# A change to a kernel

A Trainium2 kernel in Tile. Each change is traced through the code before it is run; then its result is given, and at the end why.

## The inputs

The reference program's inputs, by name, type and shape:

~~~text
x: float32 [4, 64, 256, 256]
L0_conv_z: float32 [1, 256, 33]
L0_conv_Xw1: float32 [33, 64]
L0_conv_Xb1: float32 [64]
L0_conv_Xw2: float32 [64, 64]
L0_conv_Xb2: float32 [64]
L0_conv_Xw3: float32 [64, 64]
L0_conv_Xb3: float32 [64]
L0_conv_Xwo: float32 [64, 64]
L0_conv_Xfreq: float32 [1, 64]
L0_conv_Yw1: float32 [33, 64]
L0_conv_Yb1: float32 [64]
L0_conv_Yw2: float32 [64, 64]
L0_conv_Yb2: float32 [64]
L0_conv_Yw3: float32 [64, 64]
L0_conv_Yb3: float32 [64]
L0_conv_Ywo: float32 [64, 64]
L0_conv_Yfreq: float32 [1, 64]
L0_conv_bias: float32 [64]
~~~

## The kernel

This version passes the check below.

~~~python
import math
from contextlib import ExitStack
import concourse.bass as bass
import concourse.tile as tile
from concourse import mybir
from concourse.masks import make_identity
from concourse._compat import with_exitstack
F32 = mybir.dt.float32
AF = mybir.ActivationFunctionType
ALU = mybir.AluOpType
AX = mybir.AxisListType
NB, C, L = 4, 64, 256
P, H2 = 128, 2
EMB, ORDER = 33, 64
PIX = L * L
CG = 8
STEP = 9
NJ = 29
NSAMP = (NB * PIX + STEP - 1) // STEP
EPS = 0.01
N_ITER = 5
GW = P + L
FP = 4096
TP1 = 6.28125
TP2 = 0.001934051513671875
TP3 = 2.0 * math.pi - TP1 - TP2
MAGIC = 12582912.0
@with_exitstack
def conv_whiten_kernel(ctx: ExitStack, tc: tile.TileContext, a: dict, out: bass.AP):
    nc = tc.nc
    x = a["x"]
    const = ctx.enter_context(tc.tile_pool(name="const", bufs=1))
    big = ctx.enter_context(tc.tile_pool(name="big", bufs=3))
    tpool = ctx.enter_context(tc.tile_pool(name="tpool", bufs=2))
    o1pool = ctx.enter_context(tc.tile_pool(name="o1pool", bufs=3))
    ns = ctx.enter_context(tc.tile_pool(name="ns", bufs=2))
    dram = ctx.enter_context(tc.tile_pool(name="dram", bufs=1, space=bass.MemoryType.DRAM))
    psA = ctx.enter_context(tc.tile_pool(name="psA", bufs=3, space=bass.MemoryType.PSUM))
    psB = ctx.enter_context(tc.tile_pool(name="psB", bufs=3, space=bass.MemoryType.PSUM))
    psC = ctx.enter_context(tc.tile_pool(name="psC", bufs=1, space=bass.MemoryType.PSUM))
    y_d = [dram.tile([C, PIX], F32, tag=f"y{n}", name=f"y_d{n}") for n in range(NB)]
    g_d = dram.tile([P, GW], F32, tag="g", name="g_d")
    scratch = big.tile([P, 16, L], F32, tag="out", name="scratch")
    zT = scratch[0:EMB, 0, :]
    nc.sync.dma_start(out=zT, in_=a["zT"])
    w1 = const.tile([EMB, 2 * ORDER], F32, tag="w1", name="w1")
    wbd = [const.tile([P, P], F32, tag=f"wbd{i}", name=f"wbd{i}") for i in range(3)]
    bcol = [const.tile([P, 1], F32, tag=f"bcol{i}", name=f"bcol{i}") for i in range(3)]
    freq = const.tile([P, 1], F32, tag="freq", name="freq")
    for w in wbd:
        nc.gpsimd.memset(w, 0.0)
    for i, f in enumerate("XY"):
        half = slice(i * ORDER, (i + 1) * ORDER)
        nc.sync.dma_start(out=w1[:, half], in_=a[f + "w1"])
        for w, name in zip(wbd, ("w2", "w3", "wo")):
            nc.scalar.dma_start(out=w[half, half], in_=a[f + name])
        for b, name in zip(bcol, ("b1", "b2", "b3")):
            nc.sync.dma_start(out=b[half, :], in_=a[f + name].rearrange("(p o) -> p o", o=1))
        nc.sync.dma_start(out=freq[half, :], in_=a[f + "freq"].rearrange("o p -> p o"))
    decay = scratch[:, 1, :]
    nc.scalar.dma_start(out=decay, in_=a["decay"])
    mask = const.tile([P, NB, H2, STEP], F32, tag="mask", name="mask")
    nc.scalar.dma_start(out=mask, in_=a["mask"])
    bias = const.tile([P, C], F32, tag="bias", name="bias")
    nc.scalar.dma_start(out=bias, in_=a["bias"].partition_broadcast(P))
    def load_x(g, n):
        t = big.tile([P, CG, H2, L], F32, tag="in", name=f"x_{g}_{n}")
        nc.sync.dma_start(
            out=t.rearrange("p c b w -> p (c b) w"),
            in_=x[n, g * CG : (g + 1) * CG].rearrange("c (b p) w -> p (c b) w", p=P),
        )
        return t
    steps = [(g, n) for g in range(C // CG) for n in range(NB)]
    loaded = {s: load_x(*s) for s in steps[:2]}
    ident = const.tile([P, P], F32, tag="ident", name="ident")
    make_identity(nc, ident)
    ones = const.tile([P, P], F32, tag="ones", name="ones")
    nc.gpsimd.memset(ones, 1.0)
    samp = const.tile([P, NB, H2, NJ, C + 1], F32, tag="samp", name="samp")
    nc.gpsimd.memset(samp[:, :, :, :, C : C + 1], 1.0)
    h, wt = zT, w1
    for i in range(3):
        pm = psA.tile([P, H2, L], F32, tag="psA", name=f"pm{i}")
        nc.tensor.matmul(pm[:, 0, :], lhsT=wt, rhs=h, start=True, stop=True)
        arg, k, nxt = (scratch[:, 2 + 3 * i + u, :] for u in range(3))
        nc.vector.tensor_scalar(arg, pm[:, 0, :], bcol[i], freq, ALU.add, ALU.mult)
        nc.vector.tensor_scalar(k, arg, 1.0 / (2.0 * math.pi), MAGIC, ALU.mult, ALU.add)
        nc.vector.tensor_scalar(k, k, MAGIC, None, ALU.subtract)
        for part in (TP1, TP2, TP3):
            nc.vector.scalar_tensor_tensor(arg, k, -part, arg, ALU.mult, ALU.add)
        nc.vector.tensor_scalar(arg, arg, 3.1415925, -3.1415925, ALU.min, ALU.max)
        nc.scalar.activation(nxt, arg, AF.Sin)
        h = nxt
        wt = wbd[i]
    pf = psA.tile([P, H2, L], F32, tag="psA", name="pf")
    nc.tensor.matmul(pf[:, 0, :], lhsT=wt, rhs=h, start=True, stop=True)
    taps = scratch[:, 11:13, :].rearrange("p a w -> p (a w)")[:, 0:GW]
    nc.gpsimd.memset(taps[:, L:GW], 0.0)
    nc.vector.tensor_tensor(taps[:, 0:L], pf[:, 0, :], decay, ALU.mult)
    nc.scalar.dma_start(out=g_d, in_=taps)
    def load_toeplitz(g):
        t = tpool.tile([P, 2, CG, L], F32, tag="toep", name=f"toep_{g}")
        for f in range(2):
            nc.sync.dma_start(
                out=t[:, f],
                in_=bass.AP(
                    tensor=g_d.tensor,
                    offset=g_d.offset + (f * C + g * CG) * GW,
                    ap=[[1, P], [GW, CG], [1, L]],
                ),
            )
        return t
    def toeplitz_product(ps, src, t):
        for m in range(H2):
            cols = slice(m * P, (m + 1) * P)
            nc.tensor.matmul(ps[:, m, :], lhsT=src[:, 0, cols], rhs=t[:, ::-1], start=True, stop=False)
            nc.tensor.matmul(
                ps[:, m, P:L], lhsT=src[:, 1, cols], rhs=t[:, : P - 1 : -1], start=False, stop=True
            )
    def pack_ops(g, n, yt):
        def op(b, s):
            nj = (L - s + STEP - 1) // STEP
            src = yt[:, :, b, s : s + STEP * (nj - 1) + 1 : STEP]
            dst = samp[:, n, b, 0:nj, g * CG : (g + 1) * CG].rearrange("p j c -> p c j")
            m = mask[:, n, b, s : s + 1]
            if s == 0:
                nc.vector.tensor_scalar(dst, src, m, None, ALU.mult)
            else:
                nc.vector.scalar_tensor_tensor(dst, src, m, dst, ALU.mult, ALU.add)
        return [(lambda b=b, s=s: op(b, s)) for b in range(H2) for s in range(STEP)]
    todo = []
    toep = {0: load_toeplitz(0)}
    pending = None
    def second(item):
        g, n, c, xt, yt, o1 = item
        p2 = psB.tile([P, H2, L], F32, tag="psB", name=f"p2_{g}_{n}_{c}")
        toeplitz_product(p2, o1, toep[g][:, 1, c, :])
        ch = g * CG + c
        nc.vector.scalar_tensor_tensor(
            yt[:, c], xt[:, c], bias[:, ch : ch + 1], p2, ALU.mult, ALU.add
        )
        for _ in range(3):
            if todo:
                todo.pop(0)()
        if c == CG - 1:
            nc.gpsimd.dma_start(
                out=y_d[n][g * CG : (g + 1) * CG, :].rearrange(
                    "c (b p w) -> p (c b) w", p=P, w=L
                ),
                in_=yt.rearrange("p c b w -> p (c b) w"),
            )
            todo.extend(pack_ops(g, n, yt))
    for i, (g, n) in enumerate(steps):
        if i + 2 < len(steps):
            loaded[steps[i + 2]] = load_x(*steps[i + 2])
        if n == 1 and g + 1 < C // CG:
            toep[g + 1] = load_toeplitz(g + 1)
        xt = loaded.pop((g, n))
        yt = big.tile([P, CG, H2, L], F32, tag="out", name=f"y_{g}_{n}")
        for c in range(CG):
            p1 = psA.tile([P, H2, L], F32, tag="psA", name=f"p1_{g}_{n}_{c}")
            toeplitz_product(p1, xt[:, c], toep[g][:, 0, c, :])
            o1 = o1pool.tile([P, H2, L], F32, tag="o1", name=f"o1_{g}_{n}_{c}")
            nc.scalar.copy(o1, p1)
            if pending is not None:
                second(pending)
            pending = (g, n, c, xt, yt, o1)
    second(pending)
    for f in todo:
        f()
    pieces = [(n, q) for n in range(NB) for q in range(PIX // 2 // FP)]
    def load_y(n, q):
        t = big.tile([P, FP], F32, tag="in", name=f"yi_{n}_{q}")
        for b in range(2):
            at = b * (PIX // 2) + q * FP
            nc.sync.dma_start(out=t[b * C : (b + 1) * C, :], in_=y_d[n][:, at : at + FP])
        return t
    loaded = {s: load_y(*s) for s in pieces[:2]}
    pc = psC.tile([C, C + 1], F32, tag="psC", name="pc")
    every = [(n, b, j) for n in range(NB) for b in range(H2) for j in range(NJ)]
    for i, (n, b, j) in enumerate(every):
        nc.tensor.matmul(
            pc,
            lhsT=samp[:, n, b, j, 0:C],
            rhs=samp[:, n, b, j, :],
            start=(i == 0),
            stop=(i == len(every) - 1),
        )
    cov = const.tile([C, C + 1], F32, tag="cov", name="cov")
    nc.vector.tensor_scalar(cov, pc, 1.0 / NSAMP, None, ALU.mult)
    twice = const.tile([C, 2, C], F32, tag="twice", name="twice")
    for b in range(2):
        nc.vector.tensor_copy(twice[:, b, :], ident[0:C, 0:C])
    pd = psC.tile([P, C + 1], F32, tag="psD", name="pd")
    nc.tensor.matmul(pd, lhsT=twice.rearrange("p b c -> p (b c)"), rhs=cov, start=True, stop=True)
    A = const.tile([P, P], F32, tag="A", name="A")
    nc.vector.tensor_scalar(A, ident, EPS, None, ALU.mult)
    mean = const.tile([P, 1], F32, tag="mean", name="mean")
    nc.vector.tensor_copy(mean, pd[:, C : C + 1])
    for b in range(2):
        half = slice(b * C, (b + 1) * C)
        nc.vector.tensor_tensor(A[half, half], pd[half, 0:C], A[half, half], ALU.add)
    def root(v, name):
        s0 = ns.tile([P, 1], F32, tag="s0", name=name + "_0")
        nc.scalar.activation(s0, v, AF.Sqrt)
        r = ns.tile([P, 1], F32, tag="rr", name=name + "_r")
        nc.vector.reciprocal(r, s0)
        s1 = ns.tile([P, 1], F32, tag="s1", name=name + "_1")
        nc.vector.scalar_tensor_tensor(s1, v, r, s0, ALU.mult, ALU.add)
        s2 = const.tile([P, 1], F32, tag=name, name=name)
        nc.vector.tensor_scalar(s2, s1, 0.5, None, ALU.mult)
        return s2
    sq = ns.tile([P, P], F32, tag="sq", name="sq")
    nc.vector.tensor_tensor(sq, A, A, ALU.mult)
    rowsum = ns.tile([P, 1], F32, tag="rowsum", name="rowsum")
    nc.vector.tensor_reduce(rowsum, sq, AX.X, ALU.add)
    pn = psC.tile([P, C + 1], F32, tag="psD", name="pn")
    nc.tensor.matmul(pn[:, 0:1], lhsT=ones, rhs=rowsum, start=True, stop=True)
    ssq = ns.tile([P, 1], F32, tag="ssq", name="ssq")
    nc.vector.tensor_scalar(ssq, pn[:, 0:1], 0.5, None, ALU.mult)
    norm = root(ssq, "norm")
    rnorm = ns.tile([P, 1], F32, tag="rnorm", name="rnorm")
    nc.vector.reciprocal(rnorm, norm)
    snorm = root(norm, "snorm")
    rsnorm = ns.tile([P, 1], F32, tag="rsnorm", name="rsnorm")
    nc.vector.reciprocal(rsnorm, snorm)
    i15 = const.tile([P, P], F32, tag="i15", name="i15")
    nc.vector.tensor_scalar(i15, ident, 1.5, None, ALU.mult)
    def product(lhsT, rhs, name):
        p = psA.tile([P, rhs.shape[1]], F32, tag="psA", name=name)
        nc.tensor.matmul(p, lhsT=lhsT, rhs=rhs, start=True, stop=True)
        return p
    def keep(p, name, tag):
        t = ns.tile([P, P], F32, tag=tag, name=name)
        nc.vector.tensor_copy(t, p)
        return t
    Y = ns.tile([P, P], F32, tag="Y", name="Y0")
    nc.vector.tensor_scalar(Y, A, rnorm, None, ALU.mult)
    Z = None
    for it in range(N_ITER):
        ZY = Y if Z is None else product(Z, Y, f"ZY{it}")
        T = ns.tile([P, P], F32, tag="T", name=f"T{it}")
        nc.vector.scalar_tensor_tensor(T, ZY, -0.5, i15, ALU.mult, ALU.add)
        newZ = T if Z is None else keep(product(T, Z, f"TZ{it}"), f"Z{it}", "Z")
        if it < N_ITER - 1:
            Y = keep(product(Y, T, f"YT{it}"), f"Y{it + 1}", "Y")
        Z = newZ
    W = const.tile([P, P], F32, tag="W", name="W")
    nc.vector.tensor_scalar(W, Z, rsnorm, None, ALU.mult)
    shift = const.tile([P, 1], F32, tag="shift", name="shift")
    nc.vector.tensor_scalar(shift, product(W, mean, "pw"), -1.0, None, ALU.mult)
    for i, (n, q) in enumerate(pieces):
        if i + 2 < len(pieces):
            loaded[pieces[i + 2]] = load_y(*pieces[i + 2])
        yt = loaded.pop((n, q))
        ot = big.tile([P, FP], F32, tag="out", name=f"o_{n}_{q}")
        for u in range(FP // 512):
            cols = slice(u * 512, (u + 1) * 512)
            pool, tag = ((psA, "psA"), (psB, "psB"))[u % 2]
            po = pool.tile([P, 512], F32, tag=tag, name=f"po_{n}_{q}_{u}")
            nc.tensor.matmul(po, lhsT=W, rhs=yt[:, cols], start=True, stop=True)
            if u % 2 == 0:
                nc.scalar.activation(ot[:, cols], po, AF.Identity, bias=shift)
            else:
                nc.vector.tensor_scalar(ot[:, cols], po, shift, None, ALU.add)
        o = out[n].rearrange("c h w -> c (h w)")
        for b in range(2):
            at = b * (PIX // 2) + q * FP
            nc.gpsimd.dma_start(out=o[:, at : at + FP], in_=ot[b * C : (b + 1) * C, :])
def _constants():
    import numpy as np
    t = np.linspace(0.0, 1.0, L).astype(np.float32)
    lo, hi = math.log(0.01) / 1.5, math.log(0.01) / 0.3
    deltas = np.linspace(lo, hi, C).astype(np.float32)
    d = np.exp(-(t[None, :] * np.abs(deltas)[:, None]).astype(np.float64))
    decay = np.concatenate([d / (2 * L), d])[:, ::-1].astype(np.float32)
    p, n, b, s = np.ogrid[0:P, 0:NB, 0:H2, 0:STEP]
    mask = ((n * PIX + (b * P + p) * L + s) % STEP == 0).astype(np.float32)
    return {"decay": decay, "mask": mask}
_MLP = [f + k for f in "XY" for k in ("w1", "b1", "w2", "b2", "w3", "b3", "wo", "freq")]
def kernel(**inputs):
    import numpy as np
    import concourse.bacc as bacc
    from concourse.bass_utils import run_bass_kernel_spmd
    given = {"x": inputs["x"], "zT": np.asarray(inputs["L0_conv_z"])[0, ::-1].T}
    for k in _MLP + ["bias"]:
        given[k] = inputs["L0_conv_" + k]
    given.update(_constants())
    nc = bacc.Bacc("TRN2", target_bir_lowering=False, num_devices=1)
    arrays, aps = {}, {}
    for k, v in given.items():
        v = np.ascontiguousarray(v)
        arrays[f"in_{k}_dram"] = v
        aps[k] = nc.dram_tensor(
            f"in_{k}_dram", v.shape, mybir.dt.from_np(v.dtype), kind="ExternalInput"
        ).ap()
    out = nc.dram_tensor("out_0_dram", (NB, C, L, L), F32, kind="ExternalOutput").ap()
    with tile.TileContext(nc) as tc:
        conv_whiten_kernel(tc, aps, out)
    r = run_bass_kernel_spmd(nc, [arrays], core_ids=[0])
    return r.results[0]["out_0_dram"]
~~~

## The check

Each version is built for the chip and then run in the instruction-level simulator with its race detector on. The run must end, and the outputs must be finite and agree with the reference within bounds. A version can fail by a data race, a semaphore race, a deadlock, NaN or inf, wrong values, a read of memory that it has not written, or a refusal by the build. The simulator fills memory that was never written with NaN and refuses most reads of bytes that still belong to an earlier tile. Tile gives a tile its slot at its first write; tiles of one tag take their slots in the order in which the code first writes them, while other ready work may be reordered; a deadlock over slots is found when the kernel is built.

## Change 1, to the kernel above

~~~diff
--- before.py
+++ after.py
@@ -6,14 +6,17 @@
 from concourse.masks import make_identity
 from concourse._compat import with_exitstack
 F32 = mybir.dt.float32
+I32 = mybir.dt.int32
 AF = mybir.ActivationFunctionType
 ALU = mybir.AluOpType
 AX = mybir.AxisListType
+AFTER = mybir.DependencyInfo(mybir.DependencyClass.Sync, mybir.DependencyReason.DATA)
 NB, C, L = 4, 64, 256
 P, H2 = 128, 2
 EMB, ORDER = 33, 64
 PIX = L * L
 CG = 8
+HP = P // 2
 STEP = 9
 NJ = 29
 NSAMP = (NB * PIX + STEP - 1) // STEP
@@ -32,19 +35,24 @@
     const = ctx.enter_context(tc.tile_pool(name="const", bufs=1))
     big = ctx.enter_context(tc.tile_pool(name="big", bufs=3))
     tpool = ctx.enter_context(tc.tile_pool(name="tpool", bufs=2))
-    o1pool = ctx.enter_context(tc.tile_pool(name="o1pool", bufs=3))
+    o1pool = ctx.enter_context(tc.tile_pool(name="o1pool", bufs=6))
     ns = ctx.enter_context(tc.tile_pool(name="ns", bufs=2))
     dram = ctx.enter_context(tc.tile_pool(name="dram", bufs=1, space=bass.MemoryType.DRAM))
-    psA = ctx.enter_context(tc.tile_pool(name="psA", bufs=3, space=bass.MemoryType.PSUM))
-    psB = ctx.enter_context(tc.tile_pool(name="psB", bufs=3, space=bass.MemoryType.PSUM))
+    psA = ctx.enter_context(tc.tile_pool(name="psA", bufs=1, space=bass.MemoryType.PSUM))
     psC = ctx.enter_context(tc.tile_pool(name="psC", bufs=1, space=bass.MemoryType.PSUM))
+    banks = [0]
+    def bank():
+        banks[0] += 1
+        return banks[0] % 7
+    def psum(j, shape, name):
+        return psA.tile(shape, F32, tag=f"psA{j}", name=name)
     y_d = [dram.tile([C, PIX], F32, tag=f"y{n}", name=f"y_d{n}") for n in range(NB)]
     g_d = dram.tile([P, GW], F32, tag="g", name="g_d")
     scratch = big.tile([P, 16, L], F32, tag="out", name="scratch")
     zT = scratch[0:EMB, 0, :]
     nc.sync.dma_start(out=zT, in_=a["zT"])
-    w1 = const.tile([EMB, 2 * ORDER], F32, tag="w1", name="w1")
-    wbd = [const.tile([P, P], F32, tag=f"wbd{i}", name=f"wbd{i}") for i in range(3)]
+    w1 = scratch[0:EMB, 13, 0:P]
+    wbd = [scratch[:, 13, P:L], scratch[:, 14, 0:P], scratch[:, 14, P:L]]
     bcol = [const.tile([P, 1], F32, tag=f"bcol{i}", name=f"bcol{i}") for i in range(3)]
     freq = const.tile([P, 1], F32, tag="freq", name="freq")
     for w in wbd:
@@ -59,16 +67,21 @@
         nc.sync.dma_start(out=freq[half, :], in_=a[f + "freq"].rearrange("o p -> p o"))
     decay = scratch[:, 1, :]
     nc.scalar.dma_start(out=decay, in_=a["decay"])
-    mask = const.tile([P, NB, H2, STEP], F32, tag="mask", name="mask")
-    nc.scalar.dma_start(out=mask, in_=a["mask"])
+    mask_in = const.tile([P, NB, H2, STEP], I32, tag="mask", name="mask_in")
+    nc.scalar.dma_start(out=mask_in, in_=a["mask"])
+    mask = psC.tile([P, NB, H2, STEP], I32, tag="mask", name="mask")
+    nc.vector.tensor_copy(mask, mask_in)
     bias = const.tile([P, C], F32, tag="bias", name="bias")
     nc.scalar.dma_start(out=bias, in_=a["bias"].partition_broadcast(P))
+    def halves(images, tile_):
+        rows = images.rearrange("c (b p w) -> p (c b) w", p=P, w=L)
+        parts = tile_.rearrange("p c b w -> p (c b) w")
+        return [(rows[HP:], parts[:HP]), (rows[:HP], parts[HP:])]
     def load_x(g, n):
         t = big.tile([P, CG, H2, L], F32, tag="in", name=f"x_{g}_{n}")
-        nc.sync.dma_start(
-            out=t.rearrange("p c b w -> p (c b) w"),
-            in_=x[n, g * CG : (g + 1) * CG].rearrange("c (b p) w -> p (c b) w", p=P),
-        )
+        images = x[n, g * CG : (g + 1) * CG].rearrange("c h w -> c (h w)")
+        for d, s in halves(images, t):
+            nc.gpsimd.dma_start(out=s, in_=d)
         return t
     steps = [(g, n) for g in range(C // CG) for n in range(NB)]
     loaded = {s: load_x(*s) for s in steps[:2]}
@@ -78,9 +91,10 @@
     nc.gpsimd.memset(ones, 1.0)
     samp = const.tile([P, NB, H2, NJ, C + 1], F32, tag="samp", name="samp")
     nc.gpsimd.memset(samp[:, :, :, :, C : C + 1], 1.0)
+    nc.gpsimd.memset(samp[:, :, :, NJ - 1, 0:C], 0.0)
     h, wt = zT, w1
     for i in range(3):
-        pm = psA.tile([P, H2, L], F32, tag="psA", name=f"pm{i}")
+        pm = psum(bank(), [P, H2, L], f"pm{i}")
         nc.tensor.matmul(pm[:, 0, :], lhsT=wt, rhs=h, start=True, stop=True)
         arg, k, nxt = (scratch[:, 2 + 3 * i + u, :] for u in range(3))
         nc.vector.tensor_scalar(arg, pm[:, 0, :], bcol[i], freq, ALU.add, ALU.mult)
@@ -92,7 +106,7 @@
         nc.scalar.activation(nxt, arg, AF.Sin)
         h = nxt
         wt = wbd[i]
-    pf = psA.tile([P, H2, L], F32, tag="psA", name="pf")
+    pf = psum(bank(), [P, H2, L], "pf")
     nc.tensor.matmul(pf[:, 0, :], lhsT=wt, rhs=h, start=True, stop=True)
     taps = scratch[:, 11:13, :].rearrange("p a w -> p (a w)")[:, 0:GW]
     nc.gpsimd.memset(taps[:, L:GW], 0.0)
@@ -101,71 +115,110 @@
     def load_toeplitz(g):
         t = tpool.tile([P, 2, CG, L], F32, tag="toep", name=f"toep_{g}")
         for f in range(2):
-            nc.sync.dma_start(
-                out=t[:, f],
-                in_=bass.AP(
-                    tensor=g_d.tensor,
-                    offset=g_d.offset + (f * C + g * CG) * GW,
-                    ap=[[1, P], [GW, CG], [1, L]],
-                ),
-            )
+            for half in range(2):
+                nc.scalar.dma_start(
+                    out=t[half * HP : (half + 1) * HP, f],
+                    in_=bass.AP(
+                        tensor=g_d.tensor,
+                        offset=g_d.offset + (f * C + g * CG) * GW,
+                        ap=[[1, HP], [GW, CG], [1, L]],
+                    ),
+                )
         return t
-    def toeplitz_product(ps, src, t):
-        for m in range(H2):
-            cols = slice(m * P, (m + 1) * P)
-            nc.tensor.matmul(ps[:, m, :], lhsT=src[:, 0, cols], rhs=t[:, ::-1], start=True, stop=False)
-            nc.tensor.matmul(
-                ps[:, m, P:L], lhsT=src[:, 1, cols], rhs=t[:, : P - 1 : -1], start=False, stop=True
-            )
+    def toeplitz_products(units):
+        sums = {}
+        fence = {}
+        for k in range(L // HP):
+            for u, unit in enumerate(units):
+                ends = []
+                for r in range(2):
+                    if unit[r] is not None and k == 0:
+                        sums[u, r] = psum(unit[r][0], [P, H2, L], unit[r][1])
+                for m in range(H2):
+                    for low in range(2):
+                        r = (k + low + 1) % 2
+                        if unit[r] is None:
+                            continue
+                        _, _, src, t = unit[r]
+                        parts = slice(low * HP, (low + 1) * HP)
+                        stop = HP * k - 1 if k else None
+                        mm = nc.tensor.matmul(
+                            sums[u, r][:, m, HP * k : L],
+                            lhsT=src[parts, k // 2, m * P : (m + 1) * P],
+                            rhs=t[parts, : stop : -1] if k else t[parts, ::-1],
+                            start=(k == 0 and m == 0),
+                            stop=(k == L // HP - 1 and m == H2 - 1),
+                            skip_group_check=True,
+                        )
+                        if m == 0 and k > 0:
+                            tc.add_manual_dep(mm.ins, fence[u].ins.name, AFTER, reason="row tiles")
+                        if m == H2 - 1:
+                            ends.append(mm.ins.name)
+                if k < L // HP - 1:
+                    fence[u] = nc.sync.nop()
+                    for name in ends:
+                        tc.add_manual_dep(fence[u].ins, name, AFTER, reason="row tiles")
+        return sums
     def pack_ops(g, n, yt):
-        def op(b, s):
+        def op(s):
             nj = (L - s + STEP - 1) // STEP
-            src = yt[:, :, b, s : s + STEP * (nj - 1) + 1 : STEP]
-            dst = samp[:, n, b, 0:nj, g * CG : (g + 1) * CG].rearrange("p j c -> p c j")
-            m = mask[:, n, b, s : s + 1]
-            if s == 0:
-                nc.vector.tensor_scalar(dst, src, m, None, ALU.mult)
-            else:
-                nc.vector.scalar_tensor_tensor(dst, src, m, dst, ALU.mult, ALU.add)
-        return [(lambda b=b, s=s: op(b, s)) for b in range(H2) for s in range(STEP)]
+            src = yt[:, :, :, s : s + STEP * (nj - 1) + 1 : STEP].rearrange("p c b j -> p b j c")
+            dst = samp[:, n, :, 0:nj, g * CG : (g + 1) * CG]
+            m = mask[:, n, :, s : s + 1].unsqueeze(3).to_broadcast([P, H2, nj, CG])
+            nc.vector.copy_predicated(dst, m, src)
+        return [(lambda s=s: op(s)) for s in range(STEP)]
     todo = []
     toep = {0: load_toeplitz(0)}
-    pending = None
-    def second(item):
-        g, n, c, xt, yt, o1 = item
-        p2 = psB.tile([P, H2, L], F32, tag="psB", name=f"p2_{g}_{n}_{c}")
-        toeplitz_product(p2, o1, toep[g][:, 1, c, :])
-        ch = g * CG + c
-        nc.vector.scalar_tensor_tensor(
-            yt[:, c], xt[:, c], bias[:, ch : ch + 1], p2, ALU.mult, ALU.add
-        )
-        for _ in range(3):
-            if todo:
-                todo.pop(0)()
-        if c == CG - 1:
-            nc.gpsimd.dma_start(
-                out=y_d[n][g * CG : (g + 1) * CG, :].rearrange(
-                    "c (b p w) -> p (c b) w", p=P, w=L
-                ),
-                in_=yt.rearrange("p c b w -> p (c b) w"),
-            )
-            todo.extend(pack_ops(g, n, yt))
-    for i, (g, n) in enumerate(steps):
-        if i + 2 < len(steps):
-            loaded[steps[i + 2]] = load_x(*steps[i + 2])
-        if n == 1 and g + 1 < C // CG:
-            toep[g + 1] = load_toeplitz(g + 1)
-        xt = loaded.pop((g, n))
-        yt = big.tile([P, CG, H2, L], F32, tag="out", name=f"y_{g}_{n}")
-        for c in range(CG):
-            p1 = psA.tile([P, H2, L], F32, tag="psA", name=f"p1_{g}_{n}_{c}")
-            toeplitz_product(p1, xt[:, c], toep[g][:, 0, c, :])
-            o1 = o1pool.tile([P, H2, L], F32, tag="o1", name=f"o1_{g}_{n}_{c}")
-            nc.scalar.copy(o1, p1)
-            if pending is not None:
-                second(pending)
-            pending = (g, n, c, xt, yt, o1)
-    second(pending)
+    pending = []
+    def group(first, second):
+        units = [[None, None] for _ in range(2)]
+        for u in range(2):
+            if second is not None:
+                g, n, c, _, _, o1s = second
+                units[u][1] = (bank(), f"p2_{g}_{n}_{c + u}", o1s[u], toep[g][:, 1, c + u, :])
+            if first is not None:
+                g, n, c, xt, _, _ = first
+                units[u][0] = (bank(), f"p1_{g}_{n}_{c + u}", xt[:, c + u], toep[g][:, 0, c + u, :])
+        sums = toeplitz_products(units)
+        for u in range(2):
+            if first is not None:
+                g, n, c, _, _, o1s = first
+                o1 = o1pool.tile([P, H2, L], F32, tag="o1", name=f"o1_{g}_{n}_{c + u}")
+                for half in range(2):
+                    nc.scalar.copy(
+                        o1.rearrange("p b (d e w) -> p (b d) e w", d=2, e=2)[:, :, half],
+                        sums[u, 0].rearrange("p b (d e w) -> p (b d) e w", d=2, e=2)[:, :, 1 - half],
+                    )
+                o1s.append(o1)
+            if second is not None:
+                g, n, c, xt, yt, _ = second
+                ch = g * CG + c + u
+                nc.vector.scalar_tensor_tensor(
+                    yt[:, c + u], xt[:, c + u], bias[:, ch : ch + 1], sums[u, 1],
+                    ALU.mult, ALU.add,
+                )
+        if second is not None:
+            for _ in range(3):
+                if todo:
+                    todo.pop(0)()
+            if c == CG - 2:
+                for d, s in halves(y_d[n][g * CG : (g + 1) * CG, :], yt):
+                    nc.gpsimd.dma_start(out=d, in_=s)
+                todo.extend(pack_ops(g, n, yt))
+    with tc.manual_schedule(engines={mybir.EngineType.PE, mybir.EngineType.SP}):
+        for i, (g, n) in enumerate(steps):
+            if i + 2 < len(steps):
+                loaded[steps[i + 2]] = load_x(*steps[i + 2])
+            if n == 1 and g + 1 < C // CG:
+                toep[g + 1] = load_toeplitz(g + 1)
+            xt = loaded.pop((g, n))
+            yt = big.tile([P, CG, H2, L], F32, tag="out", name=f"y_{g}_{n}")
+            for c in range(0, CG, 2):
+                item = (g, n, c, xt, yt, [])
+                group(item, pending.pop(0) if len(pending) == 2 else None)
+                pending.append(item)
+        for item in pending:
+            group(None, item)
     for f in todo:
         f()
     pieces = [(n, q) for n in range(NB) for q in range(PIX // 2 // FP)]
@@ -176,7 +229,7 @@
             nc.sync.dma_start(out=t[b * C : (b + 1) * C, :], in_=y_d[n][:, at : at + FP])
         return t
     loaded = {s: load_y(*s) for s in pieces[:2]}
-    pc = psC.tile([C, C + 1], F32, tag="psC", name="pc")
+    pc = psum(bank(), [C, C + 1], "pc")
     every = [(n, b, j) for n in range(NB) for b in range(H2) for j in range(NJ)]
     for i, (n, b, j) in enumerate(every):
         nc.tensor.matmul(
@@ -191,7 +244,7 @@
     twice = const.tile([C, 2, C], F32, tag="twice", name="twice")
     for b in range(2):
         nc.vector.tensor_copy(twice[:, b, :], ident[0:C, 0:C])
-    pd = psC.tile([P, C + 1], F32, tag="psD", name="pd")
+    pd = psum(bank(), [P, C + 1], "pd")
     nc.tensor.matmul(pd, lhsT=twice.rearrange("p b c -> p (b c)"), rhs=cov, start=True, stop=True)
     A = const.tile([P, P], F32, tag="A", name="A")
     nc.vector.tensor_scalar(A, ident, EPS, None, ALU.mult)
@@ -214,7 +267,7 @@
     nc.vector.tensor_tensor(sq, A, A, ALU.mult)
     rowsum = ns.tile([P, 1], F32, tag="rowsum", name="rowsum")
     nc.vector.tensor_reduce(rowsum, sq, AX.X, ALU.add)
-    pn = psC.tile([P, C + 1], F32, tag="psD", name="pn")
+    pn = psum(bank(), [P, C + 1], "pn")
     nc.tensor.matmul(pn[:, 0:1], lhsT=ones, rhs=rowsum, start=True, stop=True)
     ssq = ns.tile([P, 1], F32, tag="ssq", name="ssq")
     nc.vector.tensor_scalar(ssq, pn[:, 0:1], 0.5, None, ALU.mult)
@@ -227,7 +280,7 @@
     i15 = const.tile([P, P], F32, tag="i15", name="i15")
     nc.vector.tensor_scalar(i15, ident, 1.5, None, ALU.mult)
     def product(lhsT, rhs, name):
-        p = psA.tile([P, rhs.shape[1]], F32, tag="psA", name=name)
+        p = psum(bank(), [P, rhs.shape[1]], name)
         nc.tensor.matmul(p, lhsT=lhsT, rhs=rhs, start=True, stop=True)
         return p
     def keep(p, name, tag):
@@ -256,8 +309,7 @@
         ot = big.tile([P, FP], F32, tag="out", name=f"o_{n}_{q}")
         for u in range(FP // 512):
             cols = slice(u * 512, (u + 1) * 512)
-            pool, tag = ((psA, "psA"), (psB, "psB"))[u % 2]
-            po = pool.tile([P, 512], F32, tag=tag, name=f"po_{n}_{q}_{u}")
+            po = psum(bank(), [P, 512], f"po_{n}_{q}_{u}")
             nc.tensor.matmul(po, lhsT=W, rhs=yt[:, cols], start=True, stop=True)
             if u % 2 == 0:
                 nc.scalar.activation(ot[:, cols], po, AF.Identity, bias=shift)
@@ -275,7 +327,8 @@
     d = np.exp(-(t[None, :] * np.abs(deltas)[:, None]).astype(np.float64))
     decay = np.concatenate([d / (2 * L), d])[:, ::-1].astype(np.float32)
     p, n, b, s = np.ogrid[0:P, 0:NB, 0:H2, 0:STEP]
-    mask = ((n * PIX + (b * P + p) * L + s) % STEP == 0).astype(np.float32)
+    row = b * P + (p + HP) % P
+    mask = ((n * PIX + row * L + s) % STEP == 0).astype(np.int32)
     return {"decay": decay, "mask": mask}
 _MLP = [f + k for f in "XY" for k in ("w1", "b1", "w2", "b2", "w3", "b3", "wo", "freq")]
 def kernel(**inputs):
~~~

### Trace

**Step 1. Hunks in order.**
- Constants: adds `I32`, `AFTER`, `HP` = 64.
- Pools: `o1pool` goes from 3 to 6 buffers. `psA` becomes tags `psA0`..`psA6` with one buffer each, and `psB` is gone. `bank()` cycles through 7.
- `w1` and `wbd` become views of `scratch` rows 13 and 14.
- `mask` becomes int32 in PSUM (`psC`), copied from `mask_in`.
- `load_x` is two 64-partition gpsimd DMAs with halves swapped.
- `samp` gets a zero memset at `NJ - 1`.
- `load_toeplitz` is four scalar DMAs, both partition halves from the same offset.
- `toeplitz_products` uses K=64 row tiles, SP `nop` fences and manual dependencies.
- `pack_ops` uses `copy_predicated`, 9 ops per step.
- The main loop takes channel pairs, `second` lags two groups, under `manual_schedule` for PE and SP.
- `pc`, `pd`, `pn`, `product`, `po` take `psum(bank(), ...)`. The host mask is permuted.

**Step 2. Space.** PSUM: seven tags of one bank and `mask` (4·2·9·4 = 288 bytes, one bank) make 8.
SBUF bytes per partition: `big` 2·3·16384 = 98304. `tpool` 2·16384 = 32768. `o1pool` 6·2048 = 12288. `ns` has four 512-byte tags and seven 32-byte ones, twice: 4544. `const`: `samp` 4·2·29·65·4 = 60320; `ident`, `ones`, `twice`, `A`, `i15`, `W` 3072; `mask` 288; `cov` 288; `bias` 256; eight columns 256; together 64480.
The total is 212384. The Trainium skill's page on SBUF puts about 208 KiB within reach, so about 450 bytes are left. It fits by this sum, though small builder constants are unseen.

**Step 3. Scratch views.** Do they overlap? The MLP uses rows `2 + 3 * i + u`, so 2 to 10; `taps` has 11 and 12. `w1` is row 13 columns 0..127, `wbd` are row 13 upper and row 14. They are disjoint. Memset and DMA write each `wbd` before its matmul, and `w1` gets both halves by DMA on the 33 rows read.

**Step 4. Toeplitz values.** For partition p' of either half, `t` holds g[p'+l]. At block k, `t[parts, : stop : -1]` with stop = 64k-1 runs from 255 to 64k, so 256-64k columns, matching `HP * k : L`. Column i = 64k+j uses g[p'+255-j]; with row h = 64k+p' this is g[255-(i-h)], the old formula. k=0: 256 columns; k=2: 128; k=3: 64. The largest index is 63+255 = 318 < 384, and beyond 255 lie the zero taps.

**Step 5. Which rows meet which half?** `r = (k + low + 1) % 2`. For r=0, k=0 takes low=1 and k=1 takes low=0. `halves` puts image rows 0..63 of a block on partitions 64..127, so r=0 reads rows 0..63, then 64..127; k=2 reads block 1 with low=1, rows 128..191; k=3 rows 192..255.
For r=1, k=0 takes low=0: `o1` partitions are image columns in natural order, so 0..63, then 64..127. Correct too.
The ACT copy puts `1 - half` of each 128 free positions into `half`, so `o1`'s free axis is swapped. That axis becomes the output partition of p2, which agrees with `xt` and `yt`. The store through `halves` swaps back. The mask's `(p + HP) % P` gives the same row.

**Step 6. Written bits.** `start=(k == 0 and m == 0)` clears the full bank over all four quadrants, as output covers 128 partitions. m=1 at k=0 has no start, finds clear bits in columns 256..511 and overwrites. k=1..3 find bits set and add. No second start enters the bank, and the reader follows k=3. `skip_group_check=True` covers the two halves sharing one group.

**Step 7. Row tiles in one bank.** The Trainium skill's PSUM page says different row tiles writing one bank at once collide. The bank of (u, r=0) is written from rows 64.. at k=0 and rows 0.. at k=1. What separates them? `fence[u] = nc.sync.nop()` depends on both m=1 matmuls, and each m=0 matmul of k+1 depends on that nop. The wait precedes the nop, so its signal comes after engine completion. The trailing-nop danger is about a PE nop behind its own matmul; here the nop is on SP and waits on matmul completion.
m=1 of k+1 has no dependency of its own, but follows m=0 on PE, where matmuls start in order. Within one k, low=0 and low=1 go to different banks. Between k=0 and k=3 there are three fences per unit; none is needed after k=3 as a reader intervenes before reuse.

**Step 8. Cycle through fences?** PE order is k0u0, k0u1, k1u0; SP order is nop k0u0, nop k0u1, nop k1u0. Each waits only on earlier code. No DMA on SP sits within the pinned block, since `load_x` is on gpsimd and Toeplitz loads on scalar. `ends` is never empty: even with one of r None, the other supplies a name.

**Step 9. Slots.** A full group takes 4 banks; the next one reuses one bank of the preceding group. That bank's reader is behind finished matmuls, so PE waits but does not lock.
`o1`: group i creates two while items i-1 and i-2 hold four, six in all; i-2's reads finish with group i.
`in`: `load_x` for i+2 needs the slot of i-1, freed by groups 0 and 1 of step i, which need only loaded tiles.
`out`: y of step 2 takes the third slot and y of step 3's predecessor chain frees with packs; nine ops at three per group end within three groups. To correct the count: with `scratch` first, y0 and y1 fill the other slots, and y2 reuses `scratch`, whose last reader is the `g_d` DMA. That store is before every Toeplitz load, so no cycle.
`toep`: g+1 is loaded at n=1, after g-1's last two items ended in n=0. The final two items run through `group(None, item)`.

**Step 10. Predicated copy.** Is it legal? Destination, mask and source each have three free dims [2, nj, 8]. Only the mask is in PSUM, within the one-PSUM-input rule, and SBUF inputs start at partition 0. The PSUM write of the mask is int32, 4 bytes.
Coverage: nj is 29 for s ≤ 3 and 28 for s ≥ 4. Exactly one s of nine is true per (p, n, b), so every j ≤ 27 is written once, and j=28 is written or keeps its memset zero. False positions in early ops still hold unwritten bytes; a predicated write leaves them, and all are filled before the `pc` matmuls. Whether the simulator reads the destination there, the Trainium skill does not say.

**Step 11. Tail.** `pc` accumulates alone in its bank. `pd`, `pn` and each `product` get another bank and a tracked read. `po` cycles seven single-buffer tags, each freed by ACT or DVE. `load_y` reads `y_d` after both half stores as Tile tracks them.

**Step 12. Weighing.** No fault was found. The riskiest access is the k+1 matmul into a bank last written by the other row tile; `tc.add_manual_dep(mm.ins, fence[u].ins.name, AFTER, reason="row tiles")` closes it. Residual risks are the about 450 spare bytes and the partly written `samp` under `copy_predicated`. The forecast is a pass.

Verdict before the run: it passes the check (chance of passing: 77 in 100).

### Result

The version passed the check. It also gave the right result on a Trainium2 chip.

## Why change 1 passed

A near version failed with a data race:

~~~text
PsumBankConflict: PSUM bank conflict (core 0): PE WRITE(p1_0_0_0_177) and the earlier PE WRITE(p1_0_0_0_177) both use PSUM bank 4, partitions 0-31, and nothing orders them: the earlier instruction is PE instruction #6 and engine PE is only synchronized with PE instructions through #4. PSUM collision: two Tensor Engine matmuls from different row tiles (stationary operands at SBUF partitions 64 and 0, tiling mode 64x128) write the same PSUM bank quadrant (partitions 0-127 and 0-127) without ordering. The PE array runs different row tiles of one tiling mode concurrently; on trn2 this is NRT error 1004 (PSUM_COLLISION) at 4 or more fp32 columns per matmul and silently wrong sums at 1-2 columns.
[cut]
~~~

From that version to this one (the hunks that bear on the fault; 3 others are left out):

~~~diff
--- before.py
+++ after.py
@@ -11,5 +11,5 @@
 ALU = mybir.AluOpType
 AX = mybir.AxisListType
-FENCE = mybir.DependencyInfo(mybir.DependencyClass.Sync, mybir.DependencyReason.ANTI)
+AFTER = mybir.DependencyInfo(mybir.DependencyClass.Sync, mybir.DependencyReason.DATA)
 NB, C, L = 4, 64, 256
 P, H2 = 128, 2
@@ -128,7 +128,8 @@
     def toeplitz_products(units):
         sums = {}
-        last = {}
+        fence = {}
         for k in range(L // HP):
             for u, unit in enumerate(units):
+                ends = []
                 for r in range(2):
                     if unit[r] is not None and k == 0:
@@ -151,6 +152,11 @@
                         )
                         if m == 0 and k > 0:
-                            tc.add_manual_dep(mm.ins, last[u, r], FENCE, reason="row tile")
-                        last[u, r] = mm.ins.name
+                            tc.add_manual_dep(mm.ins, fence[u].ins.name, AFTER, reason="row tiles")
+                        if m == H2 - 1:
+                            ends.append(mm.ins.name)
+                if k < L // HP - 1:
+                    fence[u] = nc.sync.nop()
+                    for name in ends:
+                        tc.add_manual_dep(fence[u].ins, name, AFTER, reason="row tiles")
         return sums
     def pack_ops(g, n, yt):
@@ -200,5 +206,5 @@
                     nc.gpsimd.dma_start(out=d, in_=s)
                 todo.extend(pack_ops(g, n, yt))
-    with tc.manual_schedule(engines={mybir.EngineType.PE}):
+    with tc.manual_schedule(engines={mybir.EngineType.PE, mybir.EngineType.SP}):
         for i, (g, n) in enumerate(steps):
             if i + 2 < len(steps):
~~~

The easiest break is two row tiles writing one PSUM bank. For `p1_0_0_0`, k=0 reads partitions 64 to 127 and k=1 reads partitions 0 to 63, and both write the bank of `sums[u, r]`. The Trainium skill's page on PSUM says software must keep different row tiles apart in one bank, and the message states the same rule.

The near version had the edge `tc.add_manual_dep(mm.ins, last[u, r], FENCE, reason="row tile")`, from one PE matmul to another. The message shows that no sufficient wait came of it: PE was synchronized only through #4, while the earlier write was #6. If ids start at 1, #1 to #4 are likely the three `pm` matmuls and `pf`, and #6 the m=1 matmul of unit 0 at k=0. Whether the reason `ANTI`, the shared engine or both dropped the wait is not isolated by any run.

Here `fence[u] = nc.sync.nop()` depends on the m=1 matmuls in `ends`, and each later m=0 matmul depends on that nop. The order now crosses PE to SP to PE, so real waits must carry it. The m=1 matmul follows its m=0 on PE. `engines={mybir.EngineType.PE, mybir.EngineType.SP}` pins both queues, and the block's loads moved off SP.

The trace in hindsight. The forecast was right, and step 7 decided it: it followed matmul, SP nop and next matmul, and separated this nop from one trailing on PE. Step 8 ruled out a cycle. Step 9 has one false phrase, "y of step 2 takes the third slot": `scratch` and the first two output tiles fill the three slots, so that tile reuses the slot of `scratch`, as the same step then says. The recount otherwise holds: 212384 bytes with about 450 spare, 8 banks, six `o1` tiles, three fences per unit, nj 29 or 28. The result settles two doubts for this build: the space fits, and `copy_predicated` over partly written `samp` is accepted. Step 7 rests on a guess that the manual edges through SP become semaphore waits; the pass bears that out.

To carry over. When a matmul sum is split over row tiles of one tiling mode that write one PSUM bank quadrant, check that each change of row tile waits for the completion of the earlier tile's matmuls. A manual edge from PE to PE, as in the near version, may leave no such wait.
